# A change to a kernel

A Trainium2 kernel in raw Bass. Each change is traced through the code before it is run; then its result is given, and at the end why.

## The inputs

From the reference program:

~~~python
kernel_name = 'mk_lm_tower_d1_tok_ids512_r4_3dceb4'
~~~

The reference program's inputs, by name, type and shape:

~~~text
x: int32 [8, 512]
mask_BS_i1_0: int32 [8, 512]
itok_BS_0_999: int32 [8, 512]
itok_BS_0_63: int32 [8, 512]
mask_BS_i0_1: int32 [8, 512]
mask_BS_b0_1: bool [8, 512]
L0_tok_emb: float32 [128, 192]
L0_tok_Wq: float32 [2, 192, 192]
L0_tok_bq: float32 [2, 192]
L0_tok_Wk: float32 [2, 192, 192]
L0_tok_bk: float32 [2, 192]
L0_tok_Wv: float32 [2, 192, 192]
L0_tok_bv: float32 [2, 192]
L0_tok_Wo: float32 [2, 192, 192]
L0_tok_bo: float32 [2, 192]
L0_tok_W1: float32 [2, 768, 192]
L0_tok_b1: float32 [2, 768]
L0_tok_W2: float32 [2, 192, 768]
L0_tok_b2: float32 [2, 192]
L0_tok_g1: float32 [2, 192]
L0_tok_beta1: float32 [2, 192]
L0_tok_g2: float32 [2, 192]
L0_tok_beta2: float32 [2, 192]
L0_tok_gf: float32 [192]
L0_tok_betaf: float32 [192]
L0_tok_Wc: float32 [128, 192]
L0_tok_bc: float32 [128]
L0_attn_ind: float32 [128, 128]
L0_attn_a1_in_w: float32 [384, 128]
L0_attn_a1_in_b: float32 [384]
L0_attn_a1_out_w: float32 [128, 128]
L0_attn_a1_out_b: float32 [128]
L0_attn_a1_ln1_g: float32 [128]
L0_attn_a1_ln1_b: float32 [128]
L0_attn_a1_ln2_g: float32 [128]
L0_attn_a1_ln2_b: float32 [128]
L0_attn_a1_l1_w: float32 [512, 128]
L0_attn_a1_l1_b: float32 [512]
L0_attn_a1_l2_w: float32 [128, 512]
L0_attn_a1_l2_b: float32 [128]
L0_attn_a2_in_w: float32 [384, 128]
L0_attn_a2_in_b: float32 [384]
L0_attn_a2_out_w: float32 [128, 128]
L0_attn_a2_out_b: float32 [128]
L0_attn_a2_ln1_g: float32 [128]
L0_attn_a2_ln1_b: float32 [128]
L0_attn_a2_ln2_g: float32 [128]
L0_attn_a2_ln2_b: float32 [128]
L0_attn_a2_l1_w: float32 [512, 128]
L0_attn_a2_l1_b: float32 [512]
L0_attn_a2_l2_w: float32 [128, 512]
L0_attn_a2_l2_b: float32 [128]
L0_ffn_ln_g: float32 [128]
L0_ffn_ln_b: float32 [128]
L0_ffn_wg_group: float32 [128, 4]
L0_ffn_wg_inner: float32 [4, 128, 8]
L0_ffn_W1: float32 [4, 8, 128, 512]
L0_ffn_b1: float32 [4, 8, 512]
L0_ffn_W2: float32 [4, 8, 512, 128]
L0_ffn_b2: float32 [4, 8, 128]
L0_ffn_gln_g: float32 [4, 128]
L0_ffn_gln_b: float32 [4, 128]
~~~

## The kernel

This version passes the check below. Parts that the changes do not touch are left out, as marked.

~~~python
from contextlib import ExitStack
import numpy as np
import concourse.bass as bass
from concourse import mybir
F32, F32R, BF16 = mybir.dt.float32, mybir.dt.float32r, mybir.dt.bfloat16
I32, U32, U8 = mybir.dt.int32, mybir.dt.uint32, mybir.dt.uint8
ALU, ACT, AX = mybir.AluOpType, mybir.ActivationFunctionType, mybir.AxisListType
P = 128
B, S = 8, 512
NT = S // P
VOCAB = 128
D, H, DH = 192, 12, 16
# ... lines 13 to 16 left out
E = 128
IH = E // DH
IF = 512 // P
# ... lines 20 to 25 left out
TB = 256
SLOTS = 4
XE = G * X
REGION = B * S + TB
# ... lines 30 to 35 left out
class Phase:
    def __init__(self, nc, name, ctx, outer, again=False):
# ... lines 38 to 41 left out
    def sb(self, name, shape, dt=F32):
        return self.ctx.enter_context(self.nc.sbuf_tensor(f"{self.name}_{name}", shape, dt))
    def psum(self, name):
        return self.ctx.enter_context(self.nc.psum_tensor(f"{self.name}_{name}", [P, 512], F32))
    def sem(self, name):
        self.sems.append(self.sem_ctx.enter_context(self.nc.semaphore(f"{self.name}_{name}")))
        return self.sems[-1]
# ... lines 49 to 59 left out
        self.eng, self.sem, self.n = eng, sem, 0
    def mark(self, ins):
        self.n += 1
        ins.then_inc(self.sem, 1)
        return self.n
    def after(self, n=None):
        self.eng.wait_ge(self.sem, self.n if n is None else n)
class Tiles:
    def __init__(self, ph, banks, order, name=""):
# ... lines 69 to 73 left out
    def claim(self, pe, key):
        n = self.number[key]
        if n >= self.ring:
            pe.wait_ge(self.free[n % self.ring], n // self.ring)
        return self.banks[n % self.ring]
    def filled(self, ins, key):
        ins.then_inc(self.full[self.number[key] % self.ring], 1)
    def take(self, eng, key):
        n = self.number[key]
        eng.wait_ge(self.full[n % self.ring], n // self.ring + 1)
        return self.banks[n % self.ring]
    def copied(self, ins, key):
        ins.then_inc(self.free[self.number[key] % self.ring], 1)
    def wait_copied(self, eng, key):
        n = self.number[key]
        eng.wait_ge(self.free[n % self.ring], n // self.ring + 1)
# ... lines 90 to 92 left out
    def claim(self, pe, key):
        assert key not in self.number
        self.number[key] = len(self.number)
        return super().claim(pe, key)
def embed(nc, a, outer, xs):
    with ExitStack() as ctx:
        ph = Phase(nc, "embed", ctx, outer, again=True)
        N = B * S
        HALF = N // 8
        ids, idsf = ph.sb("ids", [P, N], I32), ph.sb("idsf", [P, N])
# ... lines 103 to 165 left out
def tower(nc, a, outer, xs):
    with ExitStack() as ctx:
        ph = Phase(nc, "tower", ctx, outer, again=True)
# ... lines 169 to 175 left out
        ident = ph.sb("ident", [P, P])
        band = ph.sb("band", [P, BAND])
        onerow = ph.sb("onerow", [1, P], F32R)
        onesr = ph.sb("onesr", [1, P])
        heads, headrow = ph.sb("heads", [DP, KT, H]), ph.sb("headrow", [H, D])
        ones12 = ph.sb("ones12", [H, 1])
        half = ph.sb("half", [P, NT])
# ... lines 183 to 203 left out
        st6, mv = ph.sb("st6", [P, 2, NT, 6]), ph.sb("mv", [P, 2, NT, 2])
        rstd = ph.sb("rstd", [P, 2, NT])
# ... lines 206 to 210 left out
        dense = Ring(ph, [ph.psum(f"dbank{j}") for j in range(3)], "d_")
# ... lines 212 to 227 left out
        moments, roots, normed = ([ph.sem(f"{n}{ln}") for ln in range(2)] for n in ("moments", "roots", "normed"))
# ... lines 229 to 265 left out
            def by_rows(key, lhs, rhs, tiles_, kts):
                bank = dense.claim(pe, key)
                for j, t in enumerate(tiles_):
                    for k in range(kts):
                        mm = pe.matmul(bank[:, j * D:(j + 1) * D], lhs[:, k, t * P:t * P + P], rhs[:, k, :],
                                       start=(k == 0), stop=(k == kts - 1))
                dense.filled(mm, key)
# ... lines 273 to 324 left out
            def after(m, p):
                layer, x = m // B, xs[m % B]
                if p == C_OT:
                    pe.wait_ge(o_tok, NT * (m + 1) + m + 1)
                    for k in range(KT):
                        turn(("oT", m, k), x, k)
                if p in C_O:
                    for k in range(KT):
                        dense.wait_copied(pe, ("oT", m, k))
                    t = C_O.index(p)
                    by_rows(("o", m, t), oxT, wvo[layer][:, 1, :, :], (2 * t, 2 * t + 1), KT)
                if p == C_X1:
                    pe.wait_ge(normed[0], m + 1)
                    for k in range(KT):
                        turn(("x1T", m, k), x, k)
                if p in C_UP:
                    c = C_UP.index(p)
                    if c == 0:
                        pe.wait_ge(loads_in["ffn", layer], 64)
                        for k in range(KT):
                            dense.wait_copied(pe, ("x1T", m, k))
                    bank = dense.claim(pe, ("up", m, c))
                    for k in range(KT):
                        mm = pe.matmul(bank[:, :], w1[:, k, c * P:c * P + P], oxT[:, k, :],
                                       start=(k == 0), stop=(k == KT - 1))
                    dense.filled(mm, ("up", m, c))
                if p in C_DOWN:
                    t = C_DOWN.index(p)
                    if t == 0:
                        for c in range(FC):
                            dense.wait_copied(pe, ("up", m, c))
                    by_rows(("down", m, t), hid, w2, (t,), FC)
# ... lines 357 to 419 left out
        def _(sp):
# ... lines 421 to 428 left out
            def restack(m):
# ... lines 430 to 443 left out
                for par in range(2):
                    for buf, parts in ((q_st[j], (0, 1, 0)), (k_st[j], (2, 2, 3))):
                        c0 = 0 if buf is q_st[j] else 2
                        for row, w in enumerate(parts):
                            src = a["qk"][j, w].rearrange("(c par d) q -> par d c q", par=2, d=DH)
# ... lines 449 to 470 left out
        def _(pool):
# ... lines 472 to 480 left out
            ch = Chain(pool, pool_chain)
# ... lines 482 to 486 left out
            for g in STEPS:
# ... lines 488 to 524 left out
                if is_item(n - 1) and p == C_X1:
# ... lines 526 to 528 left out
                    for row, op in ((G1, ALU.mult), (BE1, ALU.add), (B2, ALU.add)):
                        ins = pool.tensor_tensor(base[:, :, :], (x if row == G1 else base)[:, :, :],
# ... lines 531 to 564 left out
        def _(act):
# ... lines 566 to 577 left out
            for g in STEPS:
# ... lines 579 to 634 left out
                if has_pair(g - 1):
                    _, i, _ = pair(g - 1)
                    at = len(blocks(i)) * P
# ... lines 638 to 644 left out
        def _(dve):
# ... lines 646 to 648 left out
            ch = Chain(dve, dve_chain)
# ... lines 650 to 655 left out
            def statistics(m, ln):
                x = xs[m % B]
                for t in range(NT):
                    ins = dve.bn_stats(st6[:, ln, t, :], x[:, t, :])
                ch.mark(ins)
                ch.after()
                for t in range(NT):
                    ins = dve.bn_aggr(mv[:, ln, t, :], st6[:, ln, t, :])
                ins.then_inc(moments[ln], 1)
            def normalise(m, ln):
                x = xs[m % B]
                dve.wait_ge(moments[ln], m + 1)
                dve.wait_ge(roots[ln], m + 1)
                for t in range(NT):
                    ins = dve.tensor_scalar(x[:, t, :], x[:, t, :], mv[:, ln, t, 0:1], rstd[:, ln, t:t + 1],
                                            ALU.subtract, ALU.mult)
                ins.then_inc(normed[ln], 1)
            def gather(tq):
# ... lines 674 to 688 left out
                dve.tensor_tensor(x[:, i, :].rearrange("p (h d) -> p h d", d=DH), osum[:, :, 0:DH],
                                  orec[:, :, None].broadcast_to([P, H, DH]), ALU.mult).then_inc(o_tok, 1)
# ... lines 691 to 694 left out
            def before(m, p):
# ... lines 696 to 706 left out
                if p == A_SG + 1:
# ... lines 708 to 710 left out
                    dve.tensor_scalar(pg[:, :], pg[:, :], pgst[:, 2:3], None, ALU.mult).then_inc(pg_norm, 1)
# ... lines 712 to 737 left out
            def after(m, p):
                layer, x, base = m // B, xs[m % B], xb[m % 2]
                if p in C_O:
                    t = C_O.index(p)
                    bank = dense.take(dve, ("o", m, t))
                    if t == 0:
                        for k in range(KT):
                            dense.take(dve, ("oT", m, k))
                    dense.copied(dve.tensor_tensor(
                        x[:, 2 * t:2 * t + 2, :].rearrange("p t d -> p (t d)"), bank[:, 0:2 * D],
                        base[:, 2 * t:2 * t + 2, :].rearrange("p t d -> p (t d)"), ALU.add), ("o", m, t))
                if p == C_STAT:
                    for t in range(2):
                        dense.wait_copied(dve, ("o", m, t))
                    statistics(m, 0)
                if p == C_X1 - 1:
                    normalise(m, 0)
                if p in C_UP and C_UP.index(p) % 2:
                    c = C_UP.index(p)
                    bank = dense.take(dve, ("up", m, c))
                    if m and c == 1:
                        dense.take(dve, ("down", m - 1, NT - 1))
                    dense.copied(dve.tensor_scalar(hid[:, c, :], bank[:, :], b1c[:, c:c + 1], 0.0,
                                                   ALU.add, ALU.max), ("up", m, c))
                if p in C_DOWN:
                    t = C_DOWN.index(p)
                    bank = dense.take(dve, ("down", m, t))
                    if t == 0:
                        dve.wait_ge(xb2_ready, m + 1)
                        for k in range(KT):
                            dense.take(dve, ("x1T", m, k))
                    dense.copied(dve.tensor_tensor(x[:, t, :], bank[:, 0:D], base[:, t, :], ALU.add), ("down", m, t))
            scale_queries(0)
            for g in STEPS:
# ... lines 772 to 802 left out
                if has_pair(g - 1):
                    _, i, _ = pair(g - 1)
                    at = len(blocks(i)) * P
# ... lines 806 to 814 left out
def induce(nc, a, outer, count, xs):
    with ExitStack() as ctx:
        ph = Phase(nc, "induce", ctx, outer)
        PERIOD, PAIRS, QUAD, PT = 16, IH // 2, 4, 4
        A_STAT, A_NORM, A_X, A_H, A_MOM, A_X3 = -23, -21, -19, -17, -15, -13
        A_U, A_K, A_V, A_STORE, A_STACK = -11, -9, -8, -8, -6
        S1, M1, T1, V1 = (0, 2, 4, 6), 8, (13, 15, 17, 19), (17, 21)
# ... lines 822 to 829 stand in the diff
        STEPS = range(A_STAT, (B - 1) * PERIOD + SCATTER[-1] + 1)
        I_STAT, I_NORM, I_T, I_Q, I_STACK = range(A_STAT, A_STAT + 5)
        NH, NV2 = 7, 3
        wc = ph.sb("wc", [DP, KT, E])
        fcols = ph.sb("fcols", [DP, 2, KT])
        bc = ph.sb("bc", [P, E])
        win = ph.sb("win", [E, 2, 3, E])
        wout = ph.sb("wout", [E, 2, E])
        l1, l2 = ph.sb("l1", [E, 2, 512]), ph.sb("l2", [P, 2, IF, E])
        ecols = ph.sb("ecols", [E, 2, 6])
        l1b = ph.sb("l1b", [P, 2, IF])
        erows = ph.sb("erows", [P, 2, 3, E])
        gcols, grows = ph.sb("gcols", [E, 2]), ph.sb("grows", [P, 2, E])
        wgate = ph.sb("wgate", [E, G + G * X])
        ind = ph.sb("ind", [P, 1, E])
        ident = ph.sb("ident", [P, P])
        half = ph.sb("half", [P, 2 * NT])
        onesr = ph.sb("onesr", [1, P])
        rank = ph.sb("rank", [P, X])
        upper, allones = ph.sb("upper", [P, P], BF16), ph.sb("allones", [P, P], BF16)
        ids, tail = ph.sb("ids", [P, NT, SLOTS], I32), ph.sb("tail", [1, XE], I32)
        indT, q1, indb = ph.sb("indT", [E, P]), ph.sb("q1", [E, 2, P], F32R), ph.sb("indb", [P, E])
        def some(n, name, shape, dt=F32):
            return [ph.sb(f"{name}_{j}", shape, dt) for j in range(n)]
        xT = ph.sb("xT", [DP, KT, S])
        h = some(NH, "h", [P, NT, E])
        x2, x3 = ph.sb("x2", [P, NT, E]), ph.sb("x3", [P, NT, E])
# ... lines 857 to 867 left out
        o1, y1, h1, r1, h1b = (ph.sb(n, [P, 1, E]) for n in ("o1", "y1", "y1n", "r1", "r1n"))
# ... lines 869 to 875 stand in the diff
        z = some(2, "z", [P, NT, SLOTS, ZW])
# ... lines 877 to 881 left out
        parts = ph.sb("parts", [P, NT, SLOTS, G])
        slotf, slot = ph.sb("slotf", [P, NT, SLOTS]), some(2, "slot", [P, NT, SLOTS], U32)
        coef = ph.sb("coef", [P, NT, SLOTS + 2 * G])
# ... lines 885 to 891 stand in the diff
        obank = ph.psum("obank")
# ... lines 893 to 908 stand in the diff
        scattered = [ph.sem(f"scattered{j}") for j in range(2)]
# ... lines 910 to 912 left out
        BV, BOUT, BL2 = range(3)
        ROWS = 3 * DH
# ... lines 915 to 923 left out
        def restack(sp, buf, src_of, sem):
            for row in range(3):
                src = src_of(row).rearrange("(c par d) q -> par d c q", par=2, d=DH)
                for par in range(2):
                    p = 64 * par + DH * row
                    sp.dma_start(buf[p:p + DH, :, :].bitcast(F32), src[par]).then_inc(sem, 16)
        def pad_regions(eng, half_):
            for e in range(half_, XE, 2):
                at = eng.value_load(tail[0:1, e:e + 1], min_val=0, max_val=XE * REGION - TB)
# ... lines 933 to 944 stand in the diff
                    if p in at:
                        for e in range(2):
                            exp_order[kind, m, 2 * at.index(p) + e] = len(exp_order)
        def slot_of(k, m):
            return HEAD + m % NH if k == HEAD else k
        @block.tensor
        def _(pe):
            pe.wait_ge(early_in, EARLY)
            pe.wait_ge(consts_set, 2)
            def turn(key, src, n=NT):
# ... lines 955 to 957 left out
                dense.filled(mm, key)
            def by_rows(key, lhs, rhs, n=NT):
                bank = dense.claim(pe, key)
# ... lines 961 to 966 stand in the diff
            def values(kind, m, c):
# ... lines 968 to 971 left out
                if kind == "t1":
                    bank = outs.claim(pe, ("o1", m)) if c == 0 else obank
                    for t in range(NT):
                        for j, head in enumerate(quad):
                            mm = pe.matmul(bank[32 * j:32 * j + W17, c * P:c * P + P], v1[m % 2][:, t, head, :],
                                           bufs[j][:, t * P:t * P + P], start=(t == 0), stop=(t == NT - 1),
                                           skip_group_check=True)
# ... lines 979 to 1033 left out
            def pieces(m, p):
# ... lines 1035 to 1039 left out
                if p == M2:
                    for head in (IH - 2, IH - 1):
                        scores.wait_copied(pe, ("s2", m, head))
# ... lines 1043 to 1049 stand in the diff
                            mm = pe.transpose(bank[0:DP, t * P:t * P + P], xs[m][:, t, k * DP:k * DP + DP], ident[:, :])
                        dense.filled(mm, ("xT", m, k))
                if p == A_H:
# ... lines 1053 to 1055 left out
                    for t in range(NT):
                        for k in range(KT):
                            mm = pe.matmul(bank[:, t * E:t * E + E], xT[:, k, t * P:t * P + P], wc[:, k, :],
# ... lines 1059 to 1065 stand in the diff
                        pe.wait_ge(scaled, 3)
                    dense.wait_copied(pe, ("u", m))
# ... lines 1068 to 1084 left out
                if p == Y1_T:
                    pe.wait_ge(normed, norm_order[ATT1, m])
# ... lines 1087 to 1100 left out
                if p == UK:
                    pe.wait_ge(normed, norm_order[FF1, m])
# ... lines 1103 to 1107 left out
                if p in O2_ROWS:
                    c = O2_ROWS.index(p)
                    outs.wait_copied(pe, ("o2", m, c))
# ... lines 1111 to 1114 left out
                if p == O2_T:
                    for c in range(2):
                        dense.wait_copied(pe, ("o2R", m, c))
# ... lines 1118 to 1126 stand in the diff
                    for c in (0, 1) if p == UP2[0] else (2, 3):
                        by_features(("up2", m, c), l1[:, 1, c * P:c * P + P], t2[:, :])
                if p == DOWN2:
# ... lines 1130 to 1149 stand in the diff
                        rows = slice(t * P, t * P + P)
                        pe.matmul(bank[:, c:c + G * X], zT[:, 0, rows], wgate[:, G:], start=True, stop=True)
                        mm = pe.matmul(bank[:, c + G * X:c + G * X + G], zT[:, 1, rows], wgate[:, 0:G],
# ... lines 1153 to 1165 left out
            for g in STEPS:
                if g == I_T:
                    pe.wait_ge(normed, norm_order[IND, 0])
# ... lines 1169 to 1187 left out
        def _(sp):
            for dst, src in early:
                sp.dma_start(dst[:], a[src]).then_inc(early_in, 16)
            for dst, src in late:
                sp.dma_start(dst[:], a[src]).then_inc(late_in, 16)
            def lower(at, m, buf, low):
                dense.wait_copied(sp, (("m1", "m2")[at], m))
                n = low.shape[0] // 2
                for par in range(2):
                    for part in range(2):
                        row = 64 * par + ROWS + part
                        sp.dma_start(buf[row:row + 1, :, :].bitcast(F32), low[par * n:par * n + n, part, :].bitcast(F32))\
                            .then_inc(low_in[at][m % 2], 16)
            for g in STEPS:
# ... lines 1202 to 1209 left out
                for m, p in items(g):
# ... lines 1211 to 1238 left out
                    if p == K2_STACK:
                        sp.wait_ge(k2_out, 16 * (m + 1))
                        restack(sp, k2_st[j], lambda row, m=m: a["k2"][m, (0, 0, 1)[row]], k2_in[j])
# ... lines 1242 to 1248 stand in the diff
            sp.dma_start(a["zs"][XE * REGION:XE * REGION + TB, :], a["padrows"]).then_inc(padded, 16)
            sp.wait_ge(tail_set, 1)
            pad_regions(sp, 0)
            for sem in (base_out, z_out, coef_out):
# ... lines 1253 to 1255 left out
        def _(pool):
            pool.memset(onesr[:, :], 1.0).then_inc(consts_set, 1)
            pool.memset(half[:, :], -0.5).then_inc(consts_set, 1)
# ... lines 1259 to 1263 left out
            for j in range(NV2):
                pool.memset(v2[j][:, :, DH:W17], 1.0).then_inc(consts_set, 1)
            pool.wait_ge(consts_set, 8 + NV2)
# ... lines 1267 to 1283 stand in the diff
                for m, p in items(g):
                    if p == A_STAT:
                        root(FINAL, m)
# ... lines 1287 to 1296 left out
                for m, p in items(g):
                    if p in SCATTER:
                        n = SCATTER.index(p)
# ... lines 1300 to 1306 stand in the diff
                for m, p in items(g):
                    if p == Y1 + 1:
                        dense.wait_copied(pool, ("y1", m))
# ... lines 1310 to 1345 stand in the diff
                            pool.wait_ge(base_out, 16 * m)
                        pool.tensor_tensor(base[:, :, :], h2[:, :, :], x5[:, :, :], ALU.add).then_inc(base_ready, 1)
            for j in range(2):
                pool.wait_ge(scattered[j], 16 * NT * SLOTS * B // 2)
        @block.scalar
        def _(act):
            act.wait_ge(consts_set, 1)
            for j in range(2):
                for par in range(2):
                    for row in range(64 * par + ROWS, 64 * par + ROWS + 2):
                        for buf, n in ((k1_st[j], NT), (k2_st[j], 1)):
                            act.dma_start(buf[row:row + 1, :, :].bitcast(F32).rearrange("r c (t q) -> r (c t) q", q=P),
# ... lines 1358 to 1363 stand in the diff
                        for e in range(2):
                            key = (kind, m, 2 * at.index(p) + e)
                            bank = turned.take(act, key)
                            turned.copied(act.activation(probT[exp_order[key] % PT][:, :], bank[:, :], ACT.Exp), key)
            def high(at, m, key, low):
                bank = dense.take(act, (key, m))
                if m:
                    j = (m - 1) % 2
                    act.wait_ge(low_in[at][j], 16 * 4 * ((m - 1) // 2 + 1))
                act.activation(low[:, 0, :], bank[0:low.shape[0], 0:P], ACT.Copy).then_inc(low_hi[at], 1)
            def pieces(m, p):
# ... lines 1375 to 1458 left out
                if p == Z_T:
# ... lines 1460 to 1463 left out
                    bank = dense.take(act, ("x5T", m))
                    dense.copied(act.activation(zT[:, 1, :], bank[:, :], ACT.Copy), ("x5T", m))
                if p == GATE_2:
# ... lines 1467 to 1477 stand in the diff
                    bank = dense.take(act, ("indT",))
                    dense.copied(affine(indT[:, :], bank[:, 0:P], ecols[:, 0, LG1:LG1 + 1], ecols[:, 0, LB1:LB1 + 1]),
# ... lines 1480 to 1496 left out
        def _(dve):
            dve.memset(obank[:, :], 0.0).then_inc(o_clear, 1)
            dve.wait_ge(early_in, EARLY)
            dve.wait_ge(consts_set, 8 + NV2)
            ch = Chain(dve, dve_chain)
# ... lines 1502 to 1504 left out
            def wide(t):
                return t[:, :, :].rearrange("p t d -> p (t d)")
            def statistics(k, src, n=NT, m=0):
                k = slot_of(k, m)
                for t in range(n):
                    ins = dve.bn_stats(st6[:, k, t, :], src[:, t, :])
                step(ins)
# ... lines 1512 to 1524 stand in the diff
                dense.copied(dve.scalar_tensor_tensor(dst, bank[:, 0:width], bias, high.bitcast(F32),
                                                      ALU.add, ALU.subtract), key)
            def values(key, dst, row, n):
# ... lines 1528 to 1531 left out
            def lower(at, m, key, low_):
                bank = dense.take(dve, (key, m))
                dve.wait_ge(low_hi[at], m + 1)
# ... lines 1535 to 1553 left out
            def row(j):
# ... lines 1555 to 1557 left out
            def first(src, n, hot):
# ... lines 1559 to 1570 left out
            def coefficients(m):
                dve.wait_ge(gexp_out, m + 1)
# ... lines 1573 to 1577 left out
                for j, hot in enumerate((ga, gb)):
                    for k in range(2):
                        dve.tensor_tensor(parts[:, :, 2 * j + k, :], outer_(hot), weights(4 - k)[:, :, 0:G], ALU.mult)
                    ins = dve.tensor_tensor(coef[:, :, SLOTS + j * G:SLOTS + j * G + G], outer_(hot),
                                            weights(4 - j)[:, :, G:G + 1].broadcast_to([P, NT, G]), ALU.mult)
                step(ins)
                dve.tensor_reduce(coef[:, :, 0:SLOTS], parts[:, :, :, :], AX.X, ALU.add).then_inc(coef_set, 1)
            def ranks(m):
# ... lines 1586 to 1590 left out
                for k, hot in enumerate((ga, gb)):
                    ins = dve.tensor_tensor(placed[:, k, :, :].rearrange("p t (g x) -> p t g x", g=G),
# ... lines 1593 to 1595 left out
            def slots(m):
# ... lines 1597 to 1602 left out
                if m >= 2:
                    dve.wait_ge(scattered[m % 2], 16 * NT * SLOTS * (m // 2))
                dve.tensor_copy(slot[m % 2][:, :, :], slotf[:, :, :]).then_inc(slot_set, 1)
            def pieces(m, p):
                if p == M1:
                    lower(0, m, "m1", low1)
                if p == M2:
# ... lines 1610 to 1617 stand in the diff
                        dense.take(dve, ("logits", m - 1))
                    dense.copied(dve.tensor_scalar(xT[:, 1, :], bank[0:DP, :], fcols[:, 0, 1:2], fcols[:, 1, 1:2],
                                                   ALU.mult, ALU.add), ("xT", m, 1))
# ... lines 1621 to 1638 stand in the diff
                        low((key, m), kq[:, 2 * w + 1, :], kq[:, 2 * w, :], ecols[:, blk, bias:bias + 1])
                if p == A_V:
# ... lines 1641 to 1660 left out
                if p == DOWN1:
                    bank = dense.take(dve, ("down1", m))
                    dve.wait_ge(y1b_ready, m + 1)
# ... lines 1664 to 1676 left out
                if p in O2_ROWS:
# ... lines 1678 to 1684 left out
                    dense.copied(dve.tensor_tensor(
                        o2[:, :, c * 4 * DH:(c + 1) * 4 * DH].rearrange("p t (h d) -> p t h d", d=DH),
                        o[:, :, :, 0:DH], rec[:, :, :, None].broadcast_to([P, NT, 4, DH]), ALU.mult), ("o2R", m, c))
# ... lines 1688 to 1722 stand in the diff
                    g4 = gates[:, :, :].rearrange("p (t g) x -> p t (g x)", t=NT)
                    dense.copied(dve.tensor_copy(g4[:, :, 0:G * X + G], b4[:, :, 0:G * X + G]), ("gate", m))
# ... lines 1725 to 1730 left out
                if p == GATE_2:
                    first(gc[:, :, :], 1, gb[:, :, :])
                    dve.tensor_tensor(row(2), row(1), row(0), ALU.subtract).then_inc(gexp_in, 1)
# ... lines 1734 to 1736 left out
                    dve.tensor_tensor(chosen[:, :, :].rearrange("p t (g x) -> p t g x", g=G), inner(gc),
                                      outer_(gc)[:, :, :, None].broadcast_to(full), ALU.mult).then_inc(chosen_set, 1)
# ... lines 1739 to 1743 left out
            for g in STEPS:
                if g == I_STAT:
                    statistics(IND, ind, 1)
                    dve.tensor_scalar(win[:, :, 0, :], win[:, :, 0, :], DH ** -0.5, None, ALU.mult).then_inc(scaled, 1)
                    dve.tensor_scalar(ecols[:, :, BQ], ecols[:, :, BQ], DH ** -0.5, None, ALU.mult).then_inc(scaled, 1)
                    dve.tensor_tensor(indb[:, :], ind[:, 0, :], erows[:, 0, BOUT, :], ALU.add).then_inc(scaled, 1)
# ... lines 1750 to 1762 left out
def experts(nc, a, outer, count, stored):
    with ExitStack() as ctx:
        ph = Phase(nc, "experts", ctx, outer)
        N, NTT, TC = B * S, B * S // P, S // P
# ... lines 1767 to 1771 left out
        ident = ph.sb("ident", [P, P])
# ... lines 1773 to 1779 left out
        before, mine, first = ph.sb("before", [P, XE]), ph.sb("mine", [P, XE]), ph.sb("first", [P, XE])
# ... lines 1781 to 1784 left out
        zT = [ph.sb(f"zT{j}", [E, TB]) for j in range(2)]
# ... lines 1786 to 1789 left out
        half = ph.sb("half", [P, TC * 2])
        st6, mv = ph.sb("st6", [P, 2, TC * 2, 6]), ph.sb("mv", [P, 2, TC * 2, 2])
        rstd, shift = ph.sb("rstd", [P, 2, TC * 2]), ph.sb("shift", [P, 2, TC * 2])
# ... lines 1793 to 1806 left out
        scaled, summed, moments = ph.sem("scaled"), ph.sem("summed"), ph.sem("moments")
        roots, normed, added = ph.sem("roots"), ph.sem("normed"), ph.sem("added")
# ... lines 1809 to 1811 left out
        def _(sp):
            consts = ((ident, "ident"), (glmix, "glmix"), (steps, "steps"), (tri, "tri"), (origin, "count0"),
                      (bidx, "iota"))
            for dst, src in consts:
                sp.dma_start(dst[:], a[src]).then_inc(consts_in, 16)
# ... lines 1817 to 1819 left out
            for q in range(NBLK):
                e = sp.value_load(tab[q:q + 1, 0:1], min_val=0, max_val=XE - 1)
                at = sp.value_load(tab[q:q + 1, 1:2], min_val=0, max_val=XE * REGION)
# ... lines 1823 to 1837 left out
            for b in range(B):
                if b >= 2:
                    sp.wait_ge(summed, b - 1)
                sp.dma_start(res[b % 2][:, :, :, :].rearrange("p t k d -> p t (k d)"),
                             a["yt"][b * S * SLOTS:(b + 1) * S * SLOTS, :]
                             .rearrange("(t p k) d -> p t (k d)", t=TC, k=SLOTS)).then_inc(res_in[b % 2], 16)
# ... lines 1844 to 1853 left out
        def _(pool):
# ... lines 1855 to 1865 left out
            ch = Chain(pool, pool_chain)
# ... lines 1867 to 1958 left out
        def _(dve):
            ch = Chain(dve, dve_chain)
# ... lines 1961 to 2067 left out
def pack_induce(inp):
    def arr(n):
        return np.asarray(inp["L0_" + n])
    def both(f, axis=1):
# ... lines 2072 to 2140 left out
        xs = [outer.enter_context(nc.sbuf_tensor(f"x{b}", [P, NT, D], F32)) for b in range(B)]
# ... lines 2142 to 2158 left out
~~~

## The check

Each version is built for the chip and then run in the instruction-level simulator with its race detector on. The run must end, and the outputs must be finite and agree with the reference within bounds. A version can fail by a data race, a semaphore race, a deadlock, NaN or inf, wrong values, a read of memory that it has not written, or a refusal by the build. The simulator fills memory that was never written with NaN and refuses most reads of bytes that still belong to an earlier tile.

## Change 1, to the kernel above

~~~diff
--- before.py
+++ after.py
@@ -822,8 +822,8 @@
         O1_OUT, O1_ROWS, O1_T, Y1, Y1_NORM, Y1_T = 22, 24, 26, 28, 30, 32
         UP1, DOWN1, R1_NORM, UK, K2, K2_STORE, Q_STACK, K2_STACK = 34, 36, 38, 40, 42, 43, 44, 45
         S2, M2, T2, V2 = (56, 58, 60, 62), 64, (69, 71, 73, 75), (73, 77)
-        O2_OUT, O2_ROWS, O2_T, X2, X2_BIAS, Y2 = (74, 78), (76, 80), 82, 78, 80, 84
-        Y2_MOM, Y2_NORM, Y2_SUM, Y2_T = 85, 86, 87, 88
+        O2_OUT, O2_ROWS, O2_T, X2, Y2 = (74, 78), (76, 80), 82, 78, 84
+        Y2_MOM, Y2_NORM, Y2_T = 85, 86, 88
         UP2, DOWN2, Z_NORM, X5_NORM, Z_ROWS, Z_T = (98, 99), 101, 103, 105, 104, 106
         GATE, GATE_1, GATE_2, Z_COPY, RANK, COEF, SLOT, STORE = 108, 109, 111, 112, 113, 114, 115, 118
         SCATTER = range(119, 135)
@@ -869,7 +869,8 @@
         y1b = ph.sb("y1b", [P, E])
         o1T, t1, ukT = ph.sb("o1T", [E, P]), ph.sb("t1", [E, P]), ph.sb("ukT", [E, P])
         hid1, hid2 = ph.sb("hid1", [P, IF, P]), ph.sb("hid2", [P, IF, S])
-        o2, y2, y2b, yn = (ph.sb(n, [P, NT, E]) for n in ("o2", "y2", "y2b", "yn"))
+        o2, yn = (ph.sb(n, [P, NT, E]) for n in ("o2", "yn"))
+        y2 = some(2, "y2", [P, NT, E])
         o2T, t2 = ph.sb("o2T", [E, S]), ph.sb("t2", [E, S])
         h2, x5, zn, base = (ph.sb(n, [P, NT, E]) for n in ("h2", "x5", "zn", "base"))
         zT = ph.sb("zT", [E, 2, S])
@@ -885,7 +886,7 @@
         FINAL, ATT1, FF1, ATT2, FF2, IND, HEAD = range(7)
         LNS = 7 + NH - 1
         st6, mv = ph.sb("st6", [P, LNS, NT, 6]), ph.sb("mv", [P, LNS, NT, 2])
-        rstd = ph.sb("rstd", [P, LNS, 2, NT])
+        rstd, shift = (ph.sb(n, [P, LNS, 2, NT]) for n in ("rstd", "shift"))
         scores = Ring(ph, [ph.psum(f"sbank{j}") for j in range(2)], "s_")
         turned = Ring(ph, [ph.psum(f"tbank{j}") for j in range(2)], "t_")
         dense = Ring(ph, [ph.psum(f"dbank{j}") for j in range(3)], "d_")
@@ -893,16 +894,16 @@
         outs = Ring(ph, [obank], "o_")
         early_in, late_in = ph.sem("early_in"), ph.sem("late_in")
         consts_set, scaled, ones_in, o_clear = (ph.sem(n) for n in ("consts_set", "scaled", "ones_in", "o_clear"))
-        moments, roots, normed = ph.sem("moments"), ph.sem("roots"), ph.sem("normed")
-        x2_ready, x2b_ready, y1b_ready, x5_ready = (
-            ph.sem(n) for n in ("x2_ready", "x2b_ready", "y1b_ready", "x5_ready"))
+        moments, roots = ph.sem("moments"), ph.sem("roots")
+        normed, centred = ph.sem("normed"), ph.sem("centred")
+        x2_ready, y1b_ready, x5_ready = (ph.sem(n) for n in ("x2_ready", "y1b_ready", "x5_ready"))
         split_hi, q1_hi, k2_hi = ph.sem("split_hi"), ph.sem("q1_hi"), ph.sem("k2_hi")
         q1_out, q1_in, kq_out, k2_out = (ph.sem(n) for n in ("q1_out", "q1_in", "kq_out", "k2_out"))
         k1_in, q2_in, k2_in = ([ph.sem(f"{n}{j}") for j in range(2)] for n in ("k1_in", "q2_in", "k2_in"))
         low_hi = [ph.sem(f"low_hi{n}") for n in (1, 2)]
         low_in = [[ph.sem(f"low_in{n}{j}") for j in range(2)] for n in (1, 2)]
-        y2b_ready, base_ready, z_ready, z_named = (ph.sem(n) for n in ("y2b_ready", "base_ready", "z_ready", "z_named"))
-        z_copied, gexp_in, gexp_out = ph.sem("z_copied"), ph.sem("gexp_in"), ph.sem("gexp_out")
+        base_ready, z_named = ph.sem("base_ready"), ph.sem("z_named")
+        gexp_in, gexp_out = ph.sem("gexp_in"), ph.sem("gexp_out")
         chosen_set, coef_set, slot_set, tail_set = (
             ph.sem(n) for n in ("chosen_set", "coef_set", "slot_set", "tail_set"))
         base_out, z_out, coef_out, padded = (ph.sem(n) for n in ("base_out", "z_out", "coef_out", "padded"))
@@ -933,12 +934,13 @@
                 eng.dma_start(a["zs"][bass.ds(at, TB), :], a["padrows"]).then_inc(padded, 16)
         def items(g):
             return [(m, g - m * PERIOD) for m in range(B) if A_STAT <= g - m * PERIOD <= SCATTER[-1]]
-        exp_order, stat_order, norm_order = {}, {(IND, 0): 1}, {(IND, 0): 1}
+        exp_order, stat_order, norm_order, act_order = {}, {(IND, 0): 1}, {(IND, 0): 1}, {}
         STATS = {A_STAT: FINAL, A_MOM: HEAD, Y1: ATT1, DOWN1: FF1, Y2_MOM: ATT2, DOWN2: FF2}
-        NORMS = {A_NORM: FINAL, A_X3: HEAD, Y1_NORM: ATT1, R1_NORM: FF1, Y2_NORM: ATT2, Z_NORM: FF2}
+        NORMS = {Y1_NORM: ATT1, R1_NORM: FF1}
+        ACT_NORMS = {A_NORM: FINAL, A_X3: HEAD, Y2_NORM: ATT2, Z_NORM: FF2}
         for g in STEPS:
             for m, p in items(g):
-                for numbers, at in ((stat_order, STATS), (norm_order, NORMS)):
+                for numbers, at in ((stat_order, STATS), (norm_order, NORMS), (act_order, ACT_NORMS)):
                     if p in at:
                         numbers[at[p], m] = len(numbers) + 1
                 for kind, at in (("t1", T1), ("t2", T2)):
@@ -961,6 +963,10 @@
                 for t in range(n):
                     mm = pe.matmul(bank[:, t * E:t * E + E], lhs[:, t * P:t * P + P], rhs, start=True, stop=True)
                 dense.filled(mm, key)
+            def bias_rows(bank, row, first_):
+                pe.matmul(bank[:, :].rearrange("p (t d) -> p t d", t=NT), onesr[:, :],
+                          erows[0:1, 1, row:row + 1, :].broadcast_to([1, NT, E]),
+                          start=first_, stop=False, skip_group_check=True)
             def by_features(key, w, rhs):
                 bank = dense.claim(pe, key)
                 dense.filled(pe.matmul(bank[:, 0:rhs.shape[1]], w, rhs, start=True, stop=True), key)
@@ -1043,7 +1049,7 @@
                     bank = dense.claim(pe, ("m2", m))
                     dense.filled(pe.transpose(bank[0:IH * NT, 0:P], peak2[:, :], ident[:, :]), ("m2", m))
                 if p == A_X:
-                    pe.wait_ge(normed, norm_order[FINAL, m])
+                    pe.wait_ge(centred, act_order[FINAL, m])
                     for k in range(KT):
                         bank = dense.claim(pe, ("xT", m, k))
                         for t in range(NT):
@@ -1059,7 +1065,7 @@
                                            start=(k == 0), stop=(k == KT - 1))
                     dense.filled(mm, ("logits", m))
                 if p == A_U:
-                    pe.wait_ge(normed, norm_order[HEAD, m])
+                    pe.wait_ge(centred, act_order[HEAD, m])
                     turn(("u", m), x3)
                 if p == A_K:
                     if m == 0:
@@ -1118,9 +1124,14 @@
                     turn(("o2T", m), o2)
                 if p == Y2:
                     dense.wait_copied(pe, ("o2T", m))
-                    by_rows(("y2", m), o2T, wout[:, 1, :])
+                    bank = dense.claim(pe, ("y2", m))
+                    bias_rows(bank, BOUT, True)
+                    for t in range(NT):
+                        mm = pe.matmul(bank[:, t * E:t * E + E], o2T[:, t * P:t * P + P], wout[:, 1, :],
+                                       start=False, stop=True, skip_group_check=True)
+                    dense.filled(mm, ("y2", m))
                 if p == Y2_T:
-                    pe.wait_ge(normed, norm_order[ATT2, m])
+                    pe.wait_ge(centred, act_order[ATT2, m])
                     turn(("t2T", m), yn)
                 if p in UP2:
                     dense.wait_copied(pe, ("t2T", m))
@@ -1130,20 +1141,27 @@
                     for c in range(IF):
                         dense.wait_copied(pe, ("up2", m, c))
                     bank = dense.claim(pe, ("down2", m))
+                    pe.matmul(bank[:, :], ident[:, :], h[m % NH][:, :, :].rearrange("p t d -> p (t d)"),
+                              start=True, stop=False, skip_group_check=True)
+                    bias_rows(bank, BL2, False)
                     for t in range(NT):
                         out = bank[:, t * E:t * E + E]
                         for c in range(IF):
                             mm = pe.matmul(out, hid2[:, c, t * P:t * P + P], l2[:, 1, c, :],
-                                           start=(c == 0), stop=(c == IF - 1))
+                                           start=False, stop=(c == IF - 1), skip_group_check=True)
                     dense.filled(mm, ("down2", m))
                 if p == Z_T:
-                    pe.wait_ge(normed, norm_order[FF2, m])
+                    pe.wait_ge(centred, act_order[FF2, m])
                     turn(("zT", m), zn)
                     pe.wait_ge(x5_ready, m + 1)
                     turn(("x5T", m), x5)
                 if p == GATE:
                     for key in ("zT", "x5T"):
                         dense.wait_copied(pe, (key, m))
+                    bank = dense.claim(pe, ("zR", m))
+                    for t in range(NT):
+                        mm = pe.transpose(bank[:, t * P:t * P + P], zT[:, 0, t * P:t * P + P], ident[:, :])
+                    dense.filled(mm, ("zR", m))
                     bank = dense.claim(pe, ("gate", m))
                     for t in range(NT):
                         c = t * (G + 1) * X
@@ -1242,7 +1260,7 @@
                     if p == STORE:
                         sp.wait_ge(base_ready, m + 1)
                         sp.dma_start(a["base"][m], base[:, :, :]).then_inc(base_out, 16)
-                        sp.wait_ge(z_ready, m + 1)
+                        dense.wait_copied(sp, ("zR", m))
                         sp.dma_start(a["z"][m], z[j][:, :, 0, 0:E]).then_inc(z_out, 16)
                         sp.wait_ge(coef_set, m + 1)
                         sp.dma_start(a["coef"][m], coef[:, :, :]).then_inc(coef_out, 16)
@@ -1267,17 +1285,28 @@
             ch = Chain(pool, pool_chain)
             def root(k, m, n=NT):
                 pool.wait_ge(moments, stat_order[k, m])
+                if n > 1:
+                    pool.tensor_scalar(shift[:, k, 1, 0:n], mv[:, k, 0:n, 0], -1.0, None, ALU.mult)
                 ch.mark(pool.tensor_scalar(rstd[:, k, 0, 0:n], mv[:, k, 0:n, 1], EPS, None, ALU.add))
                 ch.after()
-                pool.tensor_tensor(rstd[:, k, 0, 0:n], rstd[:, k, 0, 0:n], half[:, 0:n], ALU.pow).then_inc(roots, 1)
+                root_ = pool.tensor_tensor(rstd[:, k, 0, 0:n], rstd[:, k, 0, 0:n], half[:, 0:n], ALU.pow)
+                if n == 1:
+                    root_.then_inc(roots, 1)
+                else:
+                    ch.mark(root_)
+                    ch.after()
+                    pool.tensor_tensor(shift[:, k, 0, 0:n], shift[:, k, 1, 0:n], rstd[:, k, 0, 0:n], ALU.mult)                        .then_inc(roots, 1)
             def twice(k, m):
                 pool.wait_ge(moments, stat_order[k, m])
                 k = slot_of(k, m)
+                pool.tensor_scalar(shift[:, k, :, :], mv[:, k, None, :, 0].broadcast_to([P, 2, NT]), -1.0, None, ALU.mult)
                 pool.tensor_scalar(rstd[:, k, 0, :], mv[:, k, :, 1], EPS, None, ALU.add)
                 ch.mark(pool.tensor_scalar(rstd[:, k, 1, :], mv[:, k, :, 1], 1.0 + EPS, EPS * EPS, ALU.mult, ALU.add))
                 ch.after()
                 both = rstd[:, k, :, :].rearrange("p a t -> p (a t)")
-                pool.tensor_tensor(both, both, half[:, :], ALU.pow).then_inc(roots, 1)
+                ch.mark(pool.tensor_tensor(both, both, half[:, :], ALU.pow))
+                ch.after()
+                pool.tensor_tensor(shift[:, k, :, :], shift[:, k, :, :], rstd[:, k, :, :], ALU.mult).then_inc(roots, 1)
             for g in STEPS:
                 if g == I_STAT:
                     root(IND, 0, 1)
@@ -1300,7 +1329,8 @@
                         t, k = divmod(n, SLOTS)
                         if n == 0:
                             pool.wait_ge(slot_set, m + 1)
-                            pool.wait_ge(z_copied, m + 1)
+                            pool.wait_ge(z_named, m + 1)
+                            dense.wait_copied(pool, ("zR", m))
                         pool.indirect_dma_start(
                             out=a["zs"], out_offset=bass.IndirectOffsetOnAxis(ap=slot[m % 2][:, t, k:k + 1], axis=0),
                             in_=z[m % 2][:, t, k, :], in_offset=None).then_inc(scattered[m % 2], 16)
@@ -1310,36 +1340,13 @@
                         if m:
                             dense.wait_copied(pool, ("down1", m - 1))
                         pool.tensor_tensor(y1b[:, :], y1[:, 0, :], erows[:, 0, BL2, :], ALU.add).then_inc(y1b_ready, 1)
-                    if p == X2_BIAS:
-                        pool.wait_ge(x2_ready, m + 1)
-                        pool.tensor_tensor(x2[:, :, :], x2[:, :, :],
-                                           erows[:, 1, BOUT:BOUT + 1, :].broadcast_to([P, NT, E]), ALU.add)\
-                            .then_inc(x2b_ready, 1)
-                    if p == Y2_SUM:
-                        dense.wait_copied(pool, ("y2", m))
-                        if m:
-                            dense.wait_copied(pool, ("down2", m - 1))
-                        ch.mark(pool.tensor_tensor(y2b[:, :, :], y2[:, :, :], h[m % NH][:, :, :], ALU.add))
-                        ch.after()
-                        pool.tensor_tensor(y2b[:, :, :], y2b[:, :, :],
-                                           erows[:, 1, BL2:BL2 + 1, :].broadcast_to([P, NT, E]), ALU.add)\
-                            .then_inc(y2b_ready, 1)
                     if p == Z_ROWS:
-                        zm = z[m % 2]
                         if m == 0:
                             pool.wait_ge(late_in, LATE)
                         if m >= 2:
                             pool.wait_ge(scattered[m % 2], 16 * NT * SLOTS * (m // 2))
-                            pool.wait_ge(z_out, 16 * (m - 1))
-                        pool.wait_ge(normed, norm_order[FF2, m])
-                        first = zm[:, :, 0, 0:E]
-                        ch.mark(pool.tensor_tensor(first, zn[:, :, :], grows[:, 0:1, :].broadcast_to([P, NT, E]),
-                                                   ALU.mult))
-                        ch.after()
-                        pool.tensor_tensor(first, first, grows[:, 1:2, :].broadcast_to([P, NT, E]), ALU.add)\
-                            .then_inc(z_ready, 1)
-                        pool.tensor_scalar(zm[:, :, :, E:E + 1].bitcast(I32), ids[:, :, :, None], m * S * SLOTS, None,
-                                           ALU.add).then_inc(z_named, 1)
+                        pool.tensor_scalar(z[m % 2][:, :, :, E:E + 1].bitcast(I32), ids[:, :, :, None], m * S * SLOTS,
+                                           None, ALU.add).then_inc(z_named, 1)
                     if p == GATE:
                         pool.wait_ge(x5_ready, m + 1)
                         if m:
@@ -1358,6 +1365,12 @@
                                           onesr[:, None, :].broadcast_to([1, PAIRS * n, P])).then_inc(ones_in, 16)
             def affine(dst, src, g, b):
                 return act.activation(dst, src, ACT.Identity, scale=g, bias=b)
+            def centre(k, m, dst, src, sem, again=0):
+                act.wait_ge(roots, stat_order[k, m])
+                k = slot_of(k, m)
+                for t in range(NT):
+                    ins = affine(dst[:, t, :], src[:, t, :], rstd[:, k, again, t:t + 1], shift[:, k, again, t:t + 1])
+                ins.then_inc(sem, 1)
             def exponentials(m, p):
                 for kind, at in (("t1", T1), ("t2", T2)):
                     if p in at:
@@ -1467,11 +1480,36 @@
                     act.wait_ge(gexp_in, m + 1)
                     act.activation(gs[:, 3, :], gs[:, 2, :], ACT.Exp).then_inc(gexp_out, 1)
                 if p == Z_COPY:
-                    act.wait_ge(z_ready, m + 1)
-                    act.wait_ge(z_named, m + 1)
-                    zm = z[m % 2]
-                    act.activation(zm[:, :, 1:SLOTS, 0:E], zm[:, :, 0:1, 0:E].broadcast_to([P, NT, SLOTS - 1, E]),
-                                   ACT.Copy).then_inc(z_copied, 1)
+                    bank = dense.take(act, ("zR", m))
+                    if m >= 2:
+                        act.wait_ge(scattered[m % 2], 16 * NT * SLOTS * (m // 2))
+                        act.wait_ge(z_out, 16 * (m - 1))
+                    dense.copied(act.activation(
+                        z[m % 2][:, :, :, 0:E], bank[:, :].rearrange("p (t o d) -> p t o d", o=1, d=E)
+                        .broadcast_to([P, NT, SLOTS, E]), ACT.Copy), ("zR", m))
+                if p == A_NORM:
+                    centre(FINAL, m, xs[m], xs[m], centred)
+                if p == A_X3:
+                    if m:
+                        dense.take(act, ("u", m - 1))
+                    centre(HEAD, m, x3, h[m % NH], centred, 1)
+                if p == X2:
+                    if m:
+                        dense.wait_copied(act, ("y2", m - 1))
+                    centre(HEAD, m, x2, h[m % NH], x2_ready)
+                if p == Y2_NORM:
+                    if m:
+                        dense.take(act, ("t2T", m - 1))
+                    centre(ATT2, m, yn, y2[m % 2], centred)
+                if p == Z_NORM:
+                    if m:
+                        dense.take(act, ("zT", m - 1))
+                    centre(FF2, m, zn, h2, centred, 1)
+                if p == X5_NORM:
+                    if m:
+                        dense.take(act, ("x5T", m - 1))
+                        act.wait_ge(base_ready, m)
+                    centre(FF2, m, x5, h2, x5_ready)
             for g in STEPS:
                 if g == I_T:
                     act.wait_ge(early_in, EARLY)
@@ -1512,13 +1550,13 @@
                 for t in range(n):
                     ins = dve.bn_aggr(mv[:, k, t, :], st6[:, k, t, :])
                 ins.then_inc(moments, 1)
-            def normalise(k, m, dst, src, sem, n=NT, again=0):
+            def normalise(k, m, dst, src, sem, n):
                 dve.wait_ge(moments, stat_order[k, m])
                 dve.wait_ge(roots, stat_order[k, m])
                 k = slot_of(k, m)
                 for t in range(n):
                     ins = dve.tensor_scalar(dst[:, t, :], src[:, t, :], mv[:, k, t, 0:1],
-                                            rstd[:, k, again, t:t + 1], ALU.subtract, ALU.mult)
+                                            rstd[:, k, 0, t:t + 1], ALU.subtract, ALU.mult)
                 ins.then_inc(sem, 1)
             def low(key, dst, high, bias, width=S):
                 bank = dense.take(dve, key)
@@ -1610,8 +1648,6 @@
                     lower(1, m, "m2", low2)
                 if p == A_STAT:
                     statistics(FINAL, xs[m])
-                if p == A_NORM:
-                    normalise(FINAL, m, xs[m], xs[m], normed)
                 if p == A_X:
                     bank = dense.take(dve, ("xT", m, 1))
                     if m:
@@ -1621,18 +1657,12 @@
                 if p == A_H:
                     bank = dense.take(dve, ("logits", m))
                     if m >= NH:
-                        dve.wait_ge(y2b_ready, m - NH + 1)
+                        dense.take(dve, ("down2", m - NH))
                     dense.copied(dve.tensor_tensor(h[m % NH][:, :, :], bank[:, :].rearrange("p (t d) -> p t d", d=E),
                                                    bc[:, None, :].broadcast_to([P, NT, E]), ALU.add), ("logits", m))
                 if p == A_MOM:
                     dense.wait_copied(dve, ("logits", m))
                     statistics(HEAD, h[m % NH], m=m)
-                if p == A_X3:
-                    if m:
-                        dense.take(dve, ("u", m - 1))
-                    normalise(HEAD, m, x3, h[m % NH], normed, again=1)
-                if p == X2:
-                    normalise(HEAD, m, x2, h[m % NH], x2_ready)
                 if p == A_K:
                     for w, (key, blk, bias) in enumerate((("k1", 0, BK), ("q2", 1, BQ))):
                         dve.wait_ge(split_hi, 2 * m + w + 1)
@@ -1688,35 +1718,18 @@
                     dense.wait_copied(dve, ("o2R", m, c))
                 if p == Y2:
                     bank = dense.take(dve, ("y2", m))
-                    if m:
-                        dve.wait_ge(y2b_ready, m)
-                    dve.wait_ge(x2b_ready, m + 1)
-                    dense.copied(dve.tensor_tensor(wide(y2), bank[:, :], wide(x2), ALU.add), ("y2", m))
+                    dve.wait_ge(x2_ready, m + 1)
+                    dense.copied(dve.tensor_tensor(wide(y2[m % 2]), bank[:, :], wide(x2), ALU.add), ("y2", m))
                 if p == Y2_MOM:
                     dense.wait_copied(dve, ("y2", m))
-                    statistics(ATT2, y2)
-                if p == Y2_NORM:
-                    if m:
-                        dense.take(dve, ("t2T", m - 1))
-                    normalise(ATT2, m, yn, y2, normed)
+                    statistics(ATT2, y2[m % 2])
                 if p == DOWN2:
                     bank = dense.take(dve, ("down2", m))
-                    dve.wait_ge(y2b_ready, m + 1)
                     if m:
                         dve.wait_ge(base_ready, m)
-                    dense.copied(dve.tensor_tensor(wide(h2), bank[:, :], wide(y2b), ALU.add), ("down2", m))
+                    dense.copied(dve.tensor_tensor(wide(h2), bank[:, :], wide(y2[m % 2]), ALU.add), ("down2", m))
                     dense.wait_copied(dve, ("down2", m))
                     statistics(FF2, h2)
-                if p == Z_NORM:
-                    if m:
-                        dense.take(dve, ("zT", m - 1))
-                        dve.wait_ge(z_ready, m)
-                    normalise(FF2, m, zn, h2, normed, again=1)
-                if p == X5_NORM:
-                    if m:
-                        dense.take(dve, ("x5T", m - 1))
-                        dve.wait_ge(base_ready, m)
-                    normalise(FF2, m, x5, h2, x5_ready)
                 if p == GATE:
                     bank = dense.take(dve, ("gate", m))
                     b4 = bank[:, 0:N5 * X].rearrange("p (t c) -> p t c", t=NT)
~~~

### Trace

1. Hunks in order.
- Constants: X2_BIAS and Y2_SUM go. Z_COPY stays 112, GATE 108.
- Buffers: y2b goes, y2 becomes two [P, NT, E] buffers, and `shift` [P, LNS, 2, NT] is added.
- Semaphores: x2b_ready, y2b_ready, z_ready and z_copied go; `centred` is added.
- Orders: four norms move to `act_order`.
- PE: `bias_rows` is added, y2 and down2 accumulate in PSUM, and a new dense tile ("zR", m) is claimed at GATE before ("gate", m).
- SP: STORE waits for zR to be copied.
- Pool: roots also make `shift`; the bias and sum pieces go, and Z_ROWS only names rows.
- ACT: `centre` takes over the normalisations, and Z_COPY drains zR into z.
- DVE: loses those normalisations, and y2/down2 use y2[m % 2].

2. `shift`. In `root` the pool writes shift[:, k, 1], then a marked rstd, then `ch.after()`, then pow, mark, `ch.after()`, then the product. The first shift write carries no mark, but the rstd write after it on the same engine is marked, and `ch.after()` waits for that before the product. ACT reads after `act.wait_ge(roots, stat_order[k, m])`. For FINAL the next rewrite needs the moments of m+1 at p = -23, that is 12 steps after DVE took xT of m, and PE filled that only after `centred`. This closes.

3. Affine form: x*rstd + (-mean*rstd) equals (x-mean)*rstd. For HEAD and FF2, `twice` scales both copies of -mean by both rstd rows, and `again` picks the same row in both. The operands are [P, 1] pointers in SBUF, which ACTIVATE takes. Values agree.

4. PSUM accumulation for y2. `bias_rows(bank, BOUT, True)` covers all 4*128 = 512 columns of the bank with start=True; the four products then use start=False. One start per bank, issued first, so every later product adds. In down2 the ident product with h starts over 512 columns, and bias and hid2 products add. Both operands of the bias have one partition, 0. onesr is the first consts_set memset, under PE's wait for 2. The line that lists the loads of erows is left out.

5. Lifetime of h. PE reads h[m % 7] at DOWN2; DVE overwrites it at A_H of m+7 after `dense.take(dve, ("down2", m - NH))`, which is filled after the ident product. ACT's read for x2 precedes x2_ready, on which DVE waited at Y2, before down2. Closed.

6. y2, x2, yn, x3. y2[0] of m=0 is read by ACT at 86 and by DVE at 101, and rewritten at 84+32 = 116 by DVE. ACT's read is behind `centred`, then t2T, up2 and down2, which DVE took. x2 is rewritten after `dense.wait_copied(act, ("y2", m - 1))`. yn and x3 wait for the filled transposes that read them. All are ordered.

7. z rows. ACT writes z[m % 2][..., 0:E] after `scattered` and `z_out` for m >= 2; the pool writes column E under its own `scattered` wait. The scatter waits z_named and zR copied, and SP waits zR copied before storing. The bytes are disjoint and every reader has a wait.

8. Does zR hold a bank too long? The dense ring has three banks (`range(3)`), and claim n waits for `self.free[n % self.ring], n // self.ring`, i.e. for tile n-3 to be copied. Every other dense drain printed with both its claim and its copy has them at the same step; zR is claimed at p = 108 and copied at Z_COPY, p = 112, four steps later. The claims in between need counting.

9. Step g = 108. `items` gives p = 108-16m: m=0 at 108 (GATE), m=2 at 76 (O2_ROWS c=0), m=5 at 28 (Y1); m=7 is at -4. PE in ascending m claims
- ("zR", 0): number n
- ("gate", 0): n+1
- ("o2R", 2, 0): n+2
- ("y1", 5): n+3, on zR's bank.
The bodies that claim o2R and y1 are left out, but both are dense keys: `dense.copied(... ("o2R", m, c))` and `dense.wait_copied(pool, ("y1", m))`. PE's own item loop is also unseen; the visible loops run `for m, p in items(g)`, ascending, and the orders are numbered that way.

10. So y1 of m=5 cannot be claimed before ACT finishes Z_COPY of m=0, at ACT's step 112. Can ACT get there without PE? At step 111 ACT meets GATE_2 of m=0: `act.wait_ge(gexp_in, m + 1)`. gexp_in is incremented by DVE in its own GATE_2, step 111. DVE must first pass step 108, where `STATS` places ATT1 at Y1: the statistics of y1 of m=5 need that bank's content from PE. DVE therefore stops at 108, and gexp_in stays at 0.

11. A second path: at step 109, m=6 is at p = 13 = T1[0], and ACT does `turned.take(act, key)`. The exponentials' placement within ACT's step is left out, but the tile comes from PE's matmuls for that phase, after step 108 on PE's queue. ACT stops there already. MATMULs keep program order on PE, so nothing passes the blocked claim.

12. Would another PE item order escape? With descending m, y1 and o2R come before zR and gate at 108. Steps 109 to 111 then have no dense claim among live items: A_X and A_H would need m=8, which is absent. That cycle, with y1 on zR's bank, thus depends on the ascending order that the printed loops and `items` show. The older code had no such exposure: Z_COPY read z in SBUF, and GATE claimed only the gate bank, which DVE drains at 108.

13. Weighing. Sums, lifetimes and row order hold. The fault met first is the cycle PE (claim y1 of 5) -> ACT (Z_COPY of 0) -> DVE (gexp_in) -> PE (y1 of 5), the same on every schedule because these are fixed queue orders. The remaining doubt is PE's unseen item loop. The forecast is a deadlock at g = 108.

Verdict before the run: it deadlocks (chance of passing: 24 in 100).

### Result

The version deadlocked.

~~~text
DeadlockException: Deadlock detected!
simulate(): machine quiescent with 20 timeline(s) still parked — deadlock:
  core 0 I-21603: parked on SemWait { wait: SyncWait { sync_type: semaphore, id: 187, ant_name: Some("induce_d_free1"), wait_mode: sem_ge_imm, wait_value: Some(36), wait_reg: None }, receive_overhead_ns: 29 }
  core 0 I-23433: parked on SemWait { wait: SyncWait { sync_type: semaphore, id: 186, ant_name: Some("induce_d_free0"), wait_mode: sem_ge_imm, wait_value: Some(37), wait_reg: None }, receive_overhead_ns: 0 }
  core 0 I-24022: parked on SemWait { wait: SyncWait { sync_type: semaphore, id: 197, ant_name: Some("induce_moments"), wait_mode: sem_ge_imm, wait_value: Some(27), wait_reg: None }, receive_overhead_ns: 35 }
[cut]
~~~

## Trying a fix

The printed part of the message (the rest is cut) shows `induce_moments` >= 27. By `stat_order` that is A_MOM of m=7, g=97, so the stall precedes g=108. At g=95 DVE, in A_H of m=7, runs the changed line `dense.take(dve, ("down2", m - NH))` with NH=7: down2 of m=0, which PE fills only at 101. The logits stay undrained. Likely they are tile 106; at 96 o2R takes 107, m2 takes 108, and claim 109 parks on `d_free1` >= 36. SP's wait for m2's copy is `d_free0` >= 37. PE cannot reach 101. The early release by y2b is gone, so h needs a slot for each of the eight items: NH=8. The zR tile of steps 8 to 10 is the same slip, a drain scheduled after blocked claims; Z_COPY moves to 108.

~~~diff
--- before.py
+++ after.py
@@ -826,9 +826,9 @@
         Y2_MOM, Y2_NORM, Y2_T = 85, 86, 88
         UP2, DOWN2, Z_NORM, X5_NORM, Z_ROWS, Z_T = (98, 99), 101, 103, 105, 104, 106
-        GATE, GATE_1, GATE_2, Z_COPY, RANK, COEF, SLOT, STORE = 108, 109, 111, 112, 113, 114, 115, 118
+        GATE, GATE_1, GATE_2, Z_COPY, RANK, COEF, SLOT, STORE = 108, 109, 111, 108, 113, 114, 115, 118
         SCATTER = range(119, 135)
         STEPS = range(A_STAT, (B - 1) * PERIOD + SCATTER[-1] + 1)
         I_STAT, I_NORM, I_T, I_Q, I_STACK = range(A_STAT, A_STAT + 5)
-        NH, NV2 = 7, 3
+        NH, NV2 = 8, 3
         wc = ph.sb("wc", [DP, KT, E])
         fcols = ph.sb("fcols", [DP, 2, KT])
~~~

With B=8 and NH=8 no slot of h is reused, so A_H has no forward wait. ACT drains zR in the step that claims it, before y1 of m=5 needs the bank; scatters and stores of m-2 are issued earlier than that. The eighth h costs 2 KiB per partition and LNS grows by one, in a space total that is not printed. ACT's left-out item order and a race hidden by the stall remain as risks. Chance of passing: 77 in 100.

The patched version passed the check.

The patched version passes, so both edits together end the deadlock; it was not run on a chip. NH=8 cures the wait at 95: `m >= NH` now never holds, so the `down2` take in `A_H` is never emitted. It gives up the reuse of h slots, for one more buffer. Moving Z_COPY to 108 was not tested alone, so its need is not proven. The keys given for tiles 106 to 108 were guesses, with claims left out.

## Why change 1 failed

The rule that decides is in the code: `claim` waits for the copy of the bank's previous tile, and each engine runs its list in order. In `A_H` the take of down2 stands before `dense.copied` of the logits, so DVE holds a bank of the ring while it waits for a later product that PE can reach only through that ring: the four up2 tiles of steps 98 and 99 are claimed first.

Before the change the wait was on `y2b_ready`, made at Y2_SUM, step 87 for m = 0, eight steps ahead of the waiter.

The same unmet semaphore waits would hang a chip.

The trace in hindsight. The outcome was reached by a wrong cause. Step 5 quoted the deciding take but tested only overwriting: its "Closed." holds for the order of reads and writes of h but not for progress, since that wait, at step 95 for m = 7, needs a product issued at 101.

Step 13 is false: "The fault met first is the cycle PE (claim y1 of 5)" and "deadlock at g = 108". DVE stops at 95, so the run did not get there. For the same reason "DVE therefore stops at 108" in step 10 and "ACT stops there already" in step 11 are false of this run: ACT cannot pass A_X3 of m = 7, at step 99, because its roots need those missing moments.

Steps 8 to 11 describe a second cycle, not run by itself; it is likely real, and the patched version removes it with Z_COPY at 108. Those steps rested on left-out bodies and PE's unseen item loop. The results do not settle that doubt.

To carry over. When a reuse wait is moved to a later event, compute the step of the waiter and of the new producer for the first reuse, and check that the producer can be issued while the waiter still holds its ring bank.
